# Image-conditioned 7x7 convolution followed by a Fourier-domain mixing branch

A Trainium2 kernel in raw Bass, and a series of changes to it. Each change is traced through the code, then its result is given.

The first stage, `layer0`, overlaps two jobs over 32 steps per image: the convolution of image `b` and the preparation of image `b + 1`. Preparation covers group normalisation, a softmax with its maximum subtracted, and the filters and bias derived from it; the tables `PE_AT` and `DVE_AT` and constants such as `EXP_AT` place each piece at a step of an engine's queue. Padded images and filter bands go through DRAM, return into rings of four slots (`xs` directly, `ws` by way of `bands` and the Pool queue's `expand`), and are multiplied into two PSUM banks that the scalar engine evacuates to `stage`. Semaphores with running counts order everything, several of them raised by an initial credit such as `pe.sem_inc(step_done, XR)`. The later stages `forward`, `mix` and `backward` transform two blocks of 64 channels, mix them per frequency and add the inverse transform to the output.

## The inputs

The reference program's inputs, by name, type and shape:

~~~text
x: float32 [16, 512, 64, 64]
L0_conv_K_w: float32 [49, 512]
L0_conv_K_b: float32 [49]
L0_conv_conv0_w: float32 [512, 512]
L0_conv_conv0_b: float32 [512]
L0_conv_ln_w: float32 [512, 7, 7]
L0_conv_ln_b: float32 [512, 7, 7]
L0_conv_conv1_w: float32 [512, 512]
L0_conv_conv1_b: float32 [512]
L1_conv_weights1: float32 [64, 64, 64, 64]
L1_conv_weights2: float32 [64, 64, 64, 64]
~~~

## The kernel

This version passes the check below. Parts that the changes do not touch are left out, as marked.

~~~python
import numpy as np
from contextlib import ExitStack
import concourse.bass as bass
from concourse import mybir
from concourse.alu_op_type import AluOpType as ALU
F32 = mybir.dt.float32
ACT = mybir.ActivationFunctionType
AX = mybir.AxisListType
P = 128
B, C, H, W = 16, 512, 64, 64
HW = H * W
K = 7
TAPS = K * K
PAD = K // 2
T = C // P
GN_EPS = 1e-5
LN_EPS = 1e-5
GN_CH = 16
EROWS = 8
KBLK = H // EROWS + 1
WP = W + 2 * PAD
ERUN = KBLK * WP
XCH = EROWS * ERUN
COPIES = 4
LOADED = 2
QCH = P // (COPIES * EROWS)
QUADS = P // (QCH * EROWS)
SLOTS = QCH * QUADS
G = C // SLOTS
JQ = 2
BAND = 3 * EROWS - 1
BROW = COPIES * BAND * JQ
WIN = 2 * EROWS * JQ
XR = 4
WR = 4
GH = G // 2
TK = 64
HALF = HW // 2
NB = 512
PE_AT = {0: ["mean"], 1: ["var"], 3: ["logit_bias", "logits0"], 4: ["logits1", "logits2"],
         5: ["logits3"], 6: ["peer_max"], 8: ["total"],
         18: ["taps"], 19: ["conv0"], 20: ["ln_mean"], 21: ["ln_var"], 23: ["conv1"], 24: ["bias_fold"]}
for _n in range(9):
    PE_AT.setdefault(9 + _n, [])[:0] = ([f"gather{2 * _n}"] + ([f"gather{2 * _n + 1}"] if _n < 8 else []))
DVE_AT = {0: ["group_mean"], 1: ["group_var"], 2: ["group_rstd"], 3: ["logit_bias", "logits0"],
          4: ["logits1", "logits2"], 5: ["logits3", "logit_max"], 6: ["peer_max"],
          17: ["normalise"], 18: ["taps"], 19: ["conv0"], 20: ["ln_mean"], 21: ["ln_var"], 22: ["ln_relu"],
          23: ["conv1"]}
for _n in range(8):
    DVE_AT[9 + _n] = ["total"] * (_n == 0) + [f"turned{2 * _n}", f"turned{2 * _n + 1}"]
STATS_AT = 24
XP_AT = {1 + 2 * u: u for u in range(2 * T)}
EXP_AT = 7
ROOT_AT, LN_ROOT_AT = 1, 21
BORDER_AT = {4 + 2 * u: u for u in range(2 * T)}
IMAGE_AT = 18
BAND_AT = 25
BANDS_IN = 27
AHEAD = 2
EXPAND_AHEAD = 3
ETURN_AT = [9, 11, 13, 15]
def layer0(nc, x_in, y_out, xpad, band, kw_t, k_b, c0_t, c0_b, c1_t, c1_b, ln_w, ln_b, consts, batches):
    with ExitStack() as ctx:
        def sb(name, shape):
            return ctx.enter_context(nc.sbuf_tensor(name, shape, F32))
        def sem(name):
            return ctx.enter_context(nc.semaphore(name))
        xt = sb("xt", [P, T, HW])
        xp = sb("xp", [P, EROWS, KBLK, WP])
        z = sb("z", [P, HALF])
        e_t = sb("e_t", [P, 2, NB])
        x_t = sb("x_t", [P, 2, C])
        kw = sb("kw", [P, T, TK])
# ... lines 74 to 117 left out
        def bank(name):
            return ctx.enter_context(nc.psum_tensor(name, [P, NB], F32))
# ... lines 120 to 171 left out
        NCONST = 16 * 17
        RIMS = 7
        block = ctx.enter_context(nc.Block())
        def over_batches(eng, body, peeled=1):
            body(None)
            if batches > peeled:
                with eng.Fori(0, batches - peeled) as b:
                    body(b)
            for b in range(max(batches - peeled, 0), batches):
                body(b)
        def plan(b):
            if b is None:
                return False, 0
            if isinstance(b, int) and b == batches - 1:
                return True, None
            return True, b + 1
        @block.sync
        def _(sp):
# ... lines 190 to 196 left out
            def load_bands(b, h):
                if not (isinstance(b, int) and b == 0):
                    sp.wait_ge(expanded, b * (2 * G) - 2 * G + 2 * GH * (h + 1) + 2)
                    sp.sem_inc(sp_passed, 1)
                sp.wait_ge(band_stored, b * (16 * T) + 16 * T)
                sp.sem_inc(sp_passed, 1)
                for j in range(COPIES):
                    for ch in range(QCH):
                        off = (GH * h * SLOTS + ch) * BROW + j * BAND * JQ
                        row = band[b, off:off + WIN]
                        src = bass.AP(row.tensor, row.offset, [[JQ, EROWS], [QCH * BROW, GH * QUADS], [1, WIN]])
                        p0 = (j * QCH + ch) * EROWS
                        sp.dma_start(bands[p0:p0 + EROWS, GH * QUADS * h:GH * QUADS * (h + 1), :], src
                                     ).then_inc(bands_in[h], 16)
            def load_step(b, g):
                sp.wait_ge(step_done, b * G + g + 1)
                img = xpad[b, g * SLOTS * XCH:(g + 1) * SLOTS * XCH].rearrange("(q p w) -> p q w", q=QUADS, w=ERUN)
                for j in range(LOADED):
                    sp.dma_start(xs[32 * j:32 * j + 32, g % XR, :, 0:ERUN - j], img[:, :, j:ERUN]).then_inc(xs_in[g % XR], 16)
            def store_steps(b, g):
                sp.wait_ge(evacuated, b * G + g + 1 + 2)
                sp.sem_inc(sp_passed, 1)
                s = (g // 2) % 2
                img = y_out[b].rearrange("(s g) (k e) w -> e s g k w", g=G, e=EROWS)
                for e in range(EROWS):
                    sp.dma_start(img[e, :, g - 1:g + 1], stage[e::EROWS, s].rearrange("p g (k w) -> p g k w", w=W)
                                 ).then_inc(stored[s], 16)
            def first_steps(b, g):
                if g == 0:
                    for half in range(2):
                        sp.wait_ge(xp_stored[half], b * (16 * T) + 16 * T)
                load_step(b, g)
            def batch(b, last):
                for g in range(G):
                    if g + XR < G:
                        load_step(b, g + XR)
                    elif not last:
                        first_steps(b + 1, g + XR - G)
                    if g == 2:
                        load_bands(b, 1)
                    if g == BANDS_IN and not last:
                        load_bands(b + 1, 0)
                    if g % 2:
                        store_steps(b, g)
            load_bands(0, 0)
            for g in range(XR):
                first_steps(0, g)
            with sp.Fori(0, batches - 1) as b:
                batch(b, False)
            batch(batches - 1, True)
        @block.gpsimd
        def _(pool):
            nc.gpsimd.memset(xs[:], 0.0).then_inc(xs_clear, 1)
            nc.gpsimd.memset(bandw[:], 0.0).then_inc(xs_clear, 1)
            def load_image(b, u):
                t, part = u // 2, slice(HALF * (u % 2), HALF * (u % 2) + HALF)
                pool.dma_start(xt[:, t, part], x_in[b, t * P:(t + 1) * P].rearrange("c h w -> c (h w)")[:, part]
                               ).then_inc(x_in_s[t], 16)
            def expand(b, g):
                if g % GH == 0:
                    pool.wait_ge(bands_in[g // GH], b * (16 * COPIES * QCH) + 16 * COPIES * QCH)
                pool.wait_ge(step_done, b * G + g + 1 + XR - WR)
                for s in range(2):
                    lo = (1 - s) * EROWS * JQ
                    win = bands[:, QUADS * g:QUADS * (g + 1), lo:lo + WIN // 2]
                    nc.gpsimd.tensor_tensor(ws[:, g % WR, :, s], win.unsqueeze(2).broadcast_to([P, QUADS, QCH, WIN // 2]),
                                            ch_mask[:].unsqueeze(1).unsqueeze(3).broadcast_to([P, QUADS, QCH, WIN // 2]),
                                            ALU.mult).then_inc(expanded, 1)
            def border(b, u):
                t, half = divmod(u, 2)
                pool.wait_ge(s_kws, b + 1)
                if u >= 2:
                    pool.wait_ge(xp_stored[half], b * (16 * T) + 16 * t)
                    pool.sem_inc(pool_passed, 1)
                lo = 4 * half
                rims = [xp[:, lo:lo + 4, :, 0:PAD], xp[:, lo:lo + 4, :, WP - PAD:WP]]
                if half == 0:
                    rims += [xp[:, 0:4, KBLK - 1, PAD:WP - PAD]]
                else:
                    rims += [xp[:, EROWS - PAD:EROWS, 0, PAD:WP - PAD], xp[:, 4:EROWS - PAD, KBLK - 1, PAD:WP - PAD]]
                for rim in rims:
                    nc.gpsimd.tensor_scalar(rim, rim, 0.0, mean[:, t:t + 1], ALU.mult, ALU.add).then_inc(pads_set, 1)
                pool.wait_ge(x_padded, b * (2 * T) + u + 1)
                pool.wait_ge(pads_set, b * (RIMS * T) + RIMS * t + (RIMS if half else 3) + 1)
                dst = xpad[b].rearrange("(g s h w) -> h s g w", g=G, s=SLOTS, h=2)[half, 4 * t:4 * t + 4]
                pool.dma_start(dst, xp[:, lo:lo + 4].rearrange("p e k w -> p (e k w)")).then_inc(xp_stored[half], 16)
            def prep_at(b, g):
                if g in BORDER_AT:
                    border(b, BORDER_AT[g])
                if IMAGE_AT <= g < IMAGE_AT + 2 * T and not (isinstance(b, int) and b == batches - 1):
                    if g == IMAGE_AT:
                        pool.wait_ge(pe_step["xturn"], 32 * b + 32)
                        pool.wait_ge(x_padded, b * (2 * T) + 2 * T)
                    load_image(b + 1, g - IMAGE_AT)
                if g == BAND_AT:
                    pool.wait_ge(s_band, b + 1)
                    for t in range(T):
                        dst = band[b].rearrange("(g s w) -> s g w", g=G, s=SLOTS)[4 * t:4 * t + 4]
                        pool.dma_start(dst, bandw[:, t].rearrange("p j u q -> p (j u q)")).then_inc(band_stored, 16)
            def body(b):
                conv, a = plan(b)
                for g in range(G):
                    if conv and g + EXPAND_AHEAD < G:
                        expand(b, g + EXPAND_AHEAD)
                    elif a is not None and g + EXPAND_AHEAD >= G:
                        expand(a, g + EXPAND_AHEAD - G)
                    if a is not None:
                        prep_at(a, g)
            pool.sem_inc(expanded, 2)
            nc.gpsimd.memset(xp[:], 0.0).then_inc(pads_set, 1)
            pool.wait_ge(pads_set, 1)
            for u in range(2 * T):
                load_image(0, u)
            over_batches(pool, body, peeled=2)
        @block.scalar
        def _(act):
            act.wait_ge(consts_in, NCONST)
            act.sem_inc(evacuated, 2)
            for s in range(2):
                act.sem_inc(stored[s], 16)
            def pad_copy(b, u):
                t, half = divmod(u, 2)
                act.wait_ge(x_in_s[t], b * 32 + 32)
                if u >= 2 or not (isinstance(b, int) and b == 0):
                    act.wait_ge(xp_stored[half], b * (16 * T) + 16 * t)
                src = xt[:, t, :].rearrange("p (k h w) -> p h k w", h=EROWS, w=W)
                for lo, hi, k in ((0, 4, 0),) if half == 0 else ((4, EROWS - PAD, 0), (EROWS - PAD, EROWS, 1)):
                    rows = src[:, 0:EROWS - PAD] if k == 0 else src[:, EROWS - PAD:EROWS]
                    rows = rows[:, ::-1][:, lo - (EROWS - PAD) * k:hi - (EROWS - PAD) * k]
                    ins = nc.scalar.copy(xp[:, lo:hi, k:k + KBLK - 1, PAD:PAD + W], rows)
                ins.then_inc(x_padded, 1)
            def evacuate(b, g):
                s = (g // 2) % 2
                act.wait_ge(step_done, b * G + g + 1 + XR)
                if g == 0:
                    act.wait_ge(pe_step["cbias"], b + 1)
                    act.wait_ge(evacuated, b * G + 2)
                    nc.scalar.copy(cbias[:], bias_ps[:, 0:G]).then_inc(cbias_set, 1)
                    act.wait_ge(cbias_set, b + 1)
                if g % 2 == 0:
                    act.wait_ge(stored[s], b * (16 * EROWS * G // 4) + 16 * EROWS * (g // 4) + 16)
                nc.scalar.activation(stage[:, s, g % 2, :], conv_ps[g % 2][:], ACT.Identity,
                                     bias=cbias[:, g:g + 1]).then_inc(evacuated, 1)
            def prep_at(b, g):
                if g in XP_AT:
                    pad_copy(b, XP_AT[g])
                if g == ROOT_AT:
                    act.wait_ge(s_var, b + 1)
                    nc.scalar.activation(root[:], var[:], ACT.Sqrt).then_inc(act_root, 1)
                if g == EXP_AT:
                    act.wait_ge(s_nzmax, b + 1)
                    nc.scalar.activation(z[:], z[:], ACT.Exp, bias=nzmax[:, 0:1], accum_out=esum[:, 0:1]).then_inc(act_exp, 1)
                if g in ETURN_AT:
                    r = ETURN_AT.index(g)
                    act.wait_ge(pe_step["eturn"], 4 * b + r + 1)
                    if r >= 2:
                        act.wait_ge(pe_step["taps"], b * 16 + 4 * (r - 1))
                    nc.scalar.copy(e_t[:, r % 2, :], eturn_ps[:]).then_inc(act_eturn, 1)
                if g == LN_ROOT_AT:
                    act.wait_ge(s_lnvar, b + 1)
                    nc.scalar.activation(ln_s[:, 3:4], ln_s[:, 2:3], ACT.Sqrt).then_inc(act_root, 1)
            def body(b):
                conv, a = plan(b)
                for g in range(G):
                    if conv:
                        evacuate(b, g)
                    if a is not None:
                        prep_at(a, g)
            over_batches(act, body)
            for s in range(2):
                act.wait_ge(stored[s], batches * 16 * EROWS * G // 4 + 16)
        @block.vector
        def _(dve):
# ... lines 370 to 372 left out
            n = [0]
            base = [0]
            def done(ins):
                ins.then_inc(dve_step, 1)
                n[0] += 1
            def settle():
                dve.wait_ge(dve_step, base[0] + n[0])
            def shift(b, g):
                half = LOADED * QCH * EROWS
                dve.wait_ge(xs_in[g % XR], b * (16 * LOADED * G // XR) + 16 * LOADED * (g // XR + 1))
                v.tensor_copy(xs[half:2 * half, g % XR, :, 0:ERUN - LOADED], xs[0:half, g % XR, :, LOADED:ERUN]
                              ).then_inc(shifted, 1)
            def stats_of(b, i):
                t, k = divmod(i, HW // NB)
                if k == 0:
                    dve.wait_ge(x_in_s[t], b * 32 + 32)
                done(v.bn_stats(stats[:, t, k, :], xt[:, t, k * NB:(k + 1) * NB]))
            def stats_end(b):
                settle()
                dve.sem_inc(passed, 1)
                for t in range(T):
                    done(v.bn_aggr(mv[:, t, :], stats[:, t].rearrange("p i s -> p (i s)")))
                settle()
                dve.sem_inc(s_stat, 1)
            def group_mean(b):
                dve.wait_ge(pe_step["mean"], b + 1)
                dve.wait_ge(pads_set, RIMS * T * b + 1)
                done(v.tensor_copy(mean[:], mean_ps))
                settle()
                done(v.tensor_tensor(dev[:], mv[:, :, 0], mean[:], ALU.subtract))
                settle()
                done(v.tensor_tensor(dev[:], dev[:], dev[:], ALU.mult))
                settle()
                v.tensor_tensor(dev[:], dev[:], mv[:, :, 1], ALU.add).then_inc(s_dev, 1)
            def group_var(b):
                dve.wait_ge(pe_step["var"], b + 1)
                v.tensor_scalar(var[:], var_ps, GN_EPS, None, ALU.add).then_inc(s_var, 1)
            def group_rstd(b):
                dve.wait_ge(act_root, 2 * b + 1)
                done(v.reciprocal(rstd[:], root[:]))
                settle()
                done(v.tensor_tensor(newt[:], rstd[:], rstd[:], ALU.mult))
# ... lines 415 to 422 left out
                for t in range(T):
                    done(v.tensor_scalar(kws[:, t, :], kw[:, t, :], rstd[:, t:t + 1], None, ALU.mult))
                settle()
                dve.sem_inc(s_kws, 1)
            def logit_bias(b):
                dve.wait_ge(pe_step["zbias"], b + 1)
                done(v.tensor_tensor(zbias[:], kb2[:], zb_ps, ALU.subtract))
                settle()
            def logits(b, i):
                dve.wait_ge(pe_step["logits"], 4 * b + i + 1)
                v.tensor_scalar(z[:, i * NB:(i + 1) * NB], turn_ps[i % 2][:], zbias[:, 0:1], None, ALU.add).then_inc(s_z, 1)
            def logit_max(b):
                dve.wait_ge(s_z, 4 * b + 4)
                v.tensor_reduce(zmax[:], z[:], AX.X, ALU.max).then_inc(s_zmax, 1)
            def peer_max(b):
                dve.wait_ge(pe_step["peer"], b + 1)
                done(v.tensor_tensor(nzmax[:], zmax[:], peer_ps, ALU.max))
                settle()
                v.tensor_scalar(nzmax[:], nzmax[:], -1.0, None, ALU.mult).then_inc(s_nzmax, 1)
            def total(b):
                dve.wait_ge(pe_step["total"], b + 1)
                v.reciprocal(rsum[:], tot_ps).then_inc(s_rsum, 1)
            def turned(b, k):
                for i in (2 * k, 2 * k + 1):
                    dve.wait_ge(pe_step["xturn"], 32 * b + i + 1)
                    if k:
                        dve.wait_ge(pe_step["taps"], 16 * b + k)
                    v.tensor_copy(x_t[:, i % 2, :], turn_ps[i % 2][:]).then_inc(s_xt, 1)
            def normalise(b):
                dve.wait_ge(pe_step["taps"], 16 * b + 16)
                dve.wait_ge(s_rsum, b + 1)
                v.tensor_scalar(taps_n[:], taps_ps[:], rsum[:, 0:1], None, ALU.mult).then_inc(s_tapsn, 1)
            def taps(b):
                dve.wait_ge(pe_step["fold"], b + 1)
# ... lines 457 to 478 left out
            def ln_var(b):
                dve.wait_ge(pe_step["lnv"], b + 1)
                v.tensor_scalar(ln_s[:, 2:3], lnv_ps, LN_EPS, None, ALU.add).then_inc(s_lnvar, 1)
            def ln_relu(b):
                dve.wait_ge(act_root, 2 * b + 2)
# ... lines 484 to 499 left out
                settle()
                v.tensor_scalar(fil0[:], fil0[:], 0.0, None, ALU.max).then_inc(s_relu, 1)
            def conv1(b):
                dve.wait_ge(pe_step["conv1"], b + 1)
# ... lines 504 to 524 left out
                dve.sem_inc(s_fmask, 1)
            pieces = {f.__name__: f for f in (group_mean, group_var, group_rstd, logit_bias, logit_max, peer_max, total,
                                              normalise, taps, conv0, ln_mean, ln_var, ln_relu, conv1)}
            for i in range(4):
# ... lines 529 to 533 left out
            def body(b):
                conv, a = plan(b)
                if a is None:
                    more = False
                else:
                    more = not (isinstance(a, int) and a == batches - 1)
                    n[0], base[0] = 0, a * DVE_STEPS + chunks + T
                for g in range(G):
                    if conv and g + AHEAD < G:
                        shift(b, g + AHEAD)
                    elif a is not None and g + AHEAD >= G:
                        shift(a, g + AHEAD - G)
                    if a is not None:
                        for name in DVE_AT.get(g, ()):
                            pieces[name](a)
                    if more and g >= STATS_AT:
                        for i in range(per_step):
                            stats_of(a + 1, per_step * (g - STATS_AT) + i)
                        if g == G - 1:
                            stats_end(a + 1)
                if more:
                    assert n[0] == DVE_STEPS, n
            for i in range(chunks):
                stats_of(0, i)
            stats_end(0)
            over_batches(dve, body, peeled=2)
        @block.tensor
        def _(pe):
            mm = nc.tensor.matmul
            pe.wait_ge(consts_in, NCONST)
            pe.sem_inc(step_done, XR)
            def conv_step(b, g, s):
                if s == 0:
                    pe.wait_ge(shifted, b * G + g + 1)
                    pe.wait_ge(expanded, b * (2 * G) + 2 * g + 2 + 2)
                    pe.wait_ge(evacuated, b * G + g + 1)
                out = conv_ps[g % 2]
                for jq in range(JQ):
                    for q in range(QUADS):
                        lhs = ws[:, g % WR, q, s].rearrange("p c (e q) -> p (c e) q", q=JQ)[:, :, jq]
                        rhs = xs[:, g % XR, q, :].rearrange("p (k w) -> p k w", w=WP)[
                            :, s:s + KBLK - 1, COPIES * jq:COPIES * jq + W]
                        ins = mm(out[32 * q:32 * q + 32, :], lhs, rhs, start=s == 0 and jq == 0, stop=s == 1 and jq == JQ - 1)
                if s == 1:
                    ins.then_inc(step_done, 1)
            def mean_(b):
                pe.wait_ge(s_stat, b + 1)
                mm(mean_ps, group_avg[:], mv[:, :, 0], start=True, stop=True).then_inc(pe_step["mean"], 1)
            def var_(b):
                pe.wait_ge(s_dev, b + 1)
                mm(var_ps, group_avg[:], dev[:], start=True, stop=True).then_inc(pe_step["var"], 1)
            def logit_bias(b):
                pe.wait_ge(s_kws, b + 1)
                for h in range(2):
                    for t in range(T):
                        ins = mm(zb_ps[TK * h:TK * h + TK], kws[:, t, :], mean[:, t:t + 1], start=t == 0, stop=t == T - 1)
                ins.then_inc(pe_step["zbias"], 1)
            def logits(b, i):
                if i >= 2:
                    pe.wait_ge(s_z, 4 * b + i - 1)
                else:
                    pe.wait_ge(s_xt, 32 * b)
                for t in range(T):
                    for h in range(2):
                        ins = mm(turn_ps[i % 2][TK * h:TK * h + TK, :], kws[:, t, :],
                                 xt[:, t, HALF * h + NB * i:HALF * h + NB * (i + 1)], start=t == 0, stop=t == T - 1)
                ins.then_inc(pe_step["logits"], 1)
            def peer_max(b):
                pe.wait_ge(s_zmax, b + 1)
                mm(peer_ps, peer[:], zmax[:], start=True, stop=True).then_inc(pe_step["peer"], 1)
            def total(b):
                pe.wait_ge(act_exp, b + 1)
                mm(tot_ps, both[:], esum[:], start=True, stop=True).then_inc(pe_step["total"], 1)
            def gather(b, i):
                if i < 16 and i % 4 == 0:
                    if i:
                        pe.wait_ge(act_eturn, 4 * b + i // 4)
# ... lines 611 to 623 left out
                if i:
# ... lines 625 to 629 left out
                    for h in range(2):
                        pe.wait_ge(s_xt, 32 * b + 2 * k + h + 1)
                        lhs = e_t[:, (k // 4) % 2, (k % 4) * P + TK * h:(k % 4) * P + TK * h + TK]
                        ins = mm(taps_ps[TK * h:TK * h + TK, :], lhs, x_t[:, h, :], start=k == 0, stop=k == 15)
                    ins.then_inc(pe_step["taps"], 1)
            def taps(b):
                pe.wait_ge(s_tapsn, b + 1)
                for t in range(T):
                    ins = mm(fil_ps[:, t, :], taps_n[:, t * P:(t + 1) * P], fold[:], start=t == 0, stop=t == T - 1,
                             skip_group_check=True)
                ins.then_inc(pe_step["fold"], 1)
            def dense(b, weights, src, dst, ready, signal):
                pe.wait_ge(ready, b + 1)
                for o in range(T):
                    for t in range(T):
                        ins = mm(dst[:, o, :], weights[:, t, o * P:(o + 1) * P], src[:, t, :], start=t == 0, stop=t == T - 1)
                ins.then_inc(signal, 1)
            def ln_mean(b):
                pe.wait_ge(s_fmv, b + 1)
                mm(lnm_ps, all_avg[:], fmv[:, 0:1], start=True, stop=True).then_inc(pe_step["lnm"], 1)
            def ln_var(b):
                pe.wait_ge(s_lndev, b + 1)
                mm(lnv_ps, all_avg[:], ln_s[:, 1:2], start=True, stop=True).then_inc(pe_step["lnv"], 1)
            def bias_fold(b):
                pe.wait_ge(s_fmask, b + 1)
                if not (isinstance(b, int) and b == 0):
                    pe.wait_ge(cbias_set, b)
                for t in range(T):
                    ins = mm(bias_ps[:, 0:G], slot_sel[:, t, :], fmask[:, t, :], start=t == 0, stop=t == T - 1)
                ins.then_inc(pe_step["cbias"], 1)
            steps = {"mean": mean_, "var": var_, "logit_bias": logit_bias, "peer_max": peer_max, "total": total,
                     "taps": taps, "ln_mean": ln_mean, "ln_var": ln_var, "bias_fold": bias_fold,
                     "conv0": lambda b: dense(b, c0, fil, fil2_ps, s_fil, pe_step["conv0"]),
                     "conv1": lambda b: dense(b, c1, fil0, fil_ps, s_relu, pe_step["conv1"])}
            for i in range(4):
                steps[f"logits{i}"] = lambda b, i=i: logits(b, i)
            for i in range(17):
                steps[f"gather{i}"] = lambda b, i=i: gather(b, i)
            def body(b):
                conv, a = plan(b)
                for g in range(G):
                    work = PE_AT.get(g, ()) if a is not None else ()
                    if conv:
                        conv_step(b, g, 0)
                    for name in work[:-1]:
                        steps[name](a)
                    if conv:
                        conv_step(b, g, 1)
                    for name in work[-1:]:
                        steps[name](a)
            over_batches(pe, body)
DVE_STEPS = 84
def layer0_constants():
    i = np.arange(P)
    f = np.float32
    group_avg = (i[:, None] // GN_CH == i[None] // GN_CH).astype(f) / f(GN_CH)
    peer = (i[:, None] == (i[None] + TK) % P).astype(f)
    fold = np.zeros((P, TAPS), f)
    for h in range(2):
        fold[TK * h + np.arange(TAPS), np.arange(TAPS)] = 1
    slot_sel = np.zeros((P, T, P), f)
    for t in range(T):
        slot_sel[:, t, :] = (4 * t + i[:, None] // G == i[None] // EROWS)
    step_mask = (i[:, None] % G == np.arange(G)[None]).astype(f)
    ident = np.eye(P, dtype=f)
    ch_mask = (i[:, None] // EROWS % QCH == np.arange(QCH)[None]).astype(f)
    return {"ch_mask": ch_mask, "ident": ident, "group_avg": group_avg, "all_avg": np.full((P, P), 1 / P, f), "peer": peer,
            "both": ident + peer, "fold": fold, "slot_sel": slot_sel, "step_mask": step_mask}
def layer0_layouts(K_w, K_b, c0_w, c0_b, ln_w, ln_b, c1_w, c1_b):
    def taps(a):
        return a.reshape(*a.shape[:-1], K, K)[..., ::-1, :].reshape(a.shape)
    def rows(a):
        return np.ascontiguousarray(a.reshape(T, P, -1).transpose(1, 0, 2))
# ... lines 703 to 709 left out
FCH = 64
HALFK = H // 2 + 1
SGRP = FCH // GN_CH
RI = 2
SPEC = W * RI
KQ = 16
def forward(nc, y_out, spec, consts, batches):
    with ExitStack() as ctx:
        def sb(name, shape):
            return ctx.enter_context(nc.sbuf_tensor(name, shape, F32))
        def sem(name):
            return ctx.enter_context(nc.semaphore(name))
# ... lines 722 to 735 left out
        h_ps = [ctx.enter_context(nc.psum_tensor(f"h_ps{i}", [P, NB], F32)) for i in range(2)]
        w_ps = [ctx.enter_context(nc.psum_tensor(f"w_ps{i}", [P, NB], F32)) for i in range(2)]
        s_ps = ctx.enter_context(nc.psum_tensor("s_ps", [P, NB], F32))
# ... lines 739 to 751 left out
        NH = FCH // 4
        NW = HALFK // 3
        STEPS = 20
        block = ctx.enter_context(nc.Block())
        def pairs(eng, body):
            with eng.Fori(0, batches // 2) as i:
                for k in range(2):
                    body(2 * i + k, k, 2 * i)
# ... lines 760 to 763 left out
            def body(b, k, b0):
                sp.wait_ge(img_used, b + 1)
                for blk in range(2):
                    lo = blk * (C - FCH)
                    sp.dma_start(img[FCH * blk:FCH * (blk + 1), k], y_out[b, lo:lo + FCH].rearrange("c h w -> h c w")
                                 ).then_inc(img_in[k], 16)
            pairs(sp, body)
        @block.gpsimd
        def _(pool):
            def body(b, k, b0):
                pool.wait_ge(xh_done, b * NW + NW + 2)
                pool.dma_start(spec[:, :, b, :].rearrange("k c s -> c k s"), xh[:, k]).then_inc(spec_out, 16)
                pool.wait_ge(spec_out, b * 16 + 16)
                pool.sem_inc(spec_free, 1)
            pairs(pool, body)
        @block.vector
        def _(dve):
            v = nc.vector
            counts = []
            def body(b, k, b0):
                n = [0]
                def done(ins):
                    ins.then_inc(dve_step, 1)
                    n[0] += 1
                def settle():
                    dve.wait_ge(dve_step, b * STEPS + n[0])
# ... lines 790 to 809 left out
                dve.wait_ge(pe_var, b + 1)
                v.tensor_scalar(var[:], s_ps[:, SGRP:2 * SGRP], GN_EPS, None, ALU.add).then_inc(s_var, 1)
                dve.wait_ge(s_root, b + 1)
                dve.wait_ge(s_norm, b * SGRP + 1)
# ... lines 814 to 843 left out
            def body(b, k, b0):
                act.wait_ge(s_var, b + 1)
                nc.scalar.activation(root[:], var[:], ACT.Sqrt).then_inc(s_root, 1)
                for i in range(NH):
                    act.wait_ge(h_done, b * NH + i + 1)
                    if i == 0:
                        act.wait_ge(w_done, b0 * NW + 1)
                    src = h_ps[i % 2][:, 0:4 * 2 * HALFK].rearrange("p (c g k) -> p c g k", c=4, g=2)
                    nc.scalar.copy(zh[:, k, :, 4 * i:4 * i + 4, :].rearrange("p g c k -> p c g k"), src).then_inc(zh_done, 1)
            pairs(act, body)
        @block.tensor
        def _(pe):
# ... lines 856 to 858 left out
            def body(b, k, b0):
                pe.wait_ge(s_stat, b + 1)
                mm(s_ps[:, 0:SGRP], half_avg[:], mv[:, :, 0], start=True, stop=True).then_inc(pe_mean, 1)
                pe.wait_ge(s_dev, b + 1)
                mm(s_ps[:, SGRP:2 * SGRP], half_avg[:], dev[:], start=True, stop=True).then_inc(pe_var, 1)
                pe.wait_ge(s_norm, b * SGRP + SGRP + 1)
                for i in range(NH):
                    pe.wait_ge(zh_done, b * NH + i + 1)
                    for c in range(4):
                        for r in range(RI):
                            ins = mm(h_ps[i % 2][FCH * r:FCH * r + FCH, 2 * HALFK * c:2 * HALFK * (c + 1)],
                                     img[:, k, 4 * i + c, :], fh[:, r, :], start=True, stop=True)
                    ins.then_inc(h_done, 1)
                pe.wait_ge(h_done, b * NH + NH)
                pe.sem_inc(img_used, 1)
                pe.wait_ge(zh_done, b * NH + NH + 2)
                for i in range(NW):
                    pe.wait_ge(xh_done, b * NW + i + 1)
                    for j in range(3):
                        lhs = zh[:, k].rearrange("p g c k -> p (g c) k")[:, :, 3 * i + j]
                        ins = mm(w_ps[(k * NW + i) % 2][:, SPEC * j:SPEC * (j + 1)], lhs, fw[:], start=True, stop=True)
                    ins.then_inc(w_done, 1)
            pe.sem_inc(w_done, 1)
            pairs(pe, body)
def mix(nc, w1, w2, spec, mixed, cols, consts, batches):
    with ExitStack() as ctx:
        def sb(name, shape):
            return ctx.enter_context(nc.sbuf_tensor(name, shape, F32))
        def sem(name):
            return ctx.enter_context(nc.semaphore(name))
# ... lines 889 to 897 left out
        m_ps = [ctx.enter_context(nc.psum_tensor(f"m_ps{i}", [P, NB], F32)) for i in range(2)]
        c_ps = [ctx.enter_context(nc.psum_tensor(f"c_ps{i}", [P, NB], F32)) for i in range(2)]
# ... lines 900 to 915 left out
        NC = batches * P // NB
        RB = RI * batches
        block = ctx.enter_context(nc.Block())
        def frequencies(eng, body):
            body(0, 0, 1, True)
            with eng.Fori(0, HALFK // 4) as i:
                for j in range(4):
                    body(4 * i + 1 + j, (1 + j) % 2, j // 2, j % 2 == 0)
        @block.sync
        def _(sp):
# ... lines 926 to 935 left out
            def load_spec(kx, par):
                sp.dma_start(xk[:, par], spec[kx].rearrange("c b (k r) -> c b k r", r=RI)).then_inc(xk_in[par], 16)
            def load_mixed(kx):
                sp.dma_start(yt[:], mixed[kx].rearrange("s b c -> s (b c)")).then_inc(yt_in, 16)
# ... lines 940 to 942 left out
            with sp.Fori(0, HALFK // 4 - 1) as i:
                for j in range(4):
# ... lines 945 to 949 left out
                    load_spec(kx + 1, j % 2)
                    sp.wait_ge(y_out, kx * 128)
                    sp.sem_inc(passed, 1)
                    sp.wait_ge(c_done, kx * NC)
                    load_mixed(kx - 1)
            for kx in range(HALFK - 4, HALFK + 1):
# ... lines 956 to 958 left out
                if kx + 1 < HALFK:
                    sp.wait_ge(turned, kx)
                    load_spec(kx + 1, (kx + 1) % 2)
                sp.wait_ge(y_out, kx * 128)
                sp.sem_inc(passed, 1)
                sp.wait_ge(c_done, kx * NC)
# ... lines 965 to 970 left out
            def body(kx, par, ring, first):
                a_row, b_row = (0, 1) if first else (1, 0)
                a, bb = rows_a[:, ring], rows_b[:, ring]
                if isinstance(kx, int):
                    dve.wait_ge(w0_in, 32)
                    bb, b_row = a, 0
                elif first:
                    dve.wait_ge(w_in[ring], 16 * (kx - 1 - 2 * ring) + 64)
                a = a[:, :, W * a_row:W * (a_row + 1)]
                bb = bb[:, :, W * b_row:W * (b_row + 1)]
                for i in range(W // KQ):
                    dve.wait_ge(mixed_done, 4 * kx + i + 3)
                    for blk in range(2):
                        part = slice(FCH * blk, FCH * (blk + 1))
                        out = even[part, i % 2, :, FCH * blk:FCH * (blk + 1)].rearrange("p k o -> p o k")
                        top = W - KQ * i
                        if i == 0:
                            v.tensor_tensor(out[:, :, 0:1], a[part, :, 0:1], bb[part, :, 0:1], ALU.add).then_inc(even_parts, 1)
                            v.tensor_tensor(out[:, :, 1:KQ], a[part, :, 1:KQ], bb[part, :, W - KQ + 1:W][:, :, ::-1], ALU.add
                                            ).then_inc(even_parts, 1)
                        else:
                            v.tensor_tensor(out, a[part, :, KQ * i:KQ * (i + 1)], bb[part, :, top - KQ + 1:top + 1][:, :, ::-1],
                                            ALU.add).then_inc(even_parts, 1)
                    dve.wait_ge(even_parts, 10 * kx + 2 * i + 4)
                    dve.sem_inc(even_done, 1)
            frequencies(dve, body)
        @block.scalar
        def _(act):
            act.sem_inc(y_copied, 2)
            act.sem_inc(c_copied, 2)
            def turn(kx, par):
                act.wait_ge(xk_in[par], (kx - par) * 8 + 16)
                act.wait_ge(mixed_done, 4 * kx)
                nc.scalar.copy(xr[:, par], xk[:, par].rearrange("p b k r -> p k r b")).then_inc(turned, 1)
            def mix_out(kx):
                for i in range(4):
                    act.wait_ge(mixed_done, 4 * kx + i + 1 + 4)
                    if i == 0:
                        act.wait_ge(y_out, kx * 128)
                    nc.scalar.copy(yk[:, 4 * i:4 * i + 4].rearrange("p s c -> p (s c)"), m_ps[i % 2][:]
                                   ).then_inc(y_copied, 1)
                act.wait_ge(y_copied, 4 * kx + 4 + 2)
                dst = mixed[kx].rearrange("(s q r) b c -> q r b s c", q=4, r=RI)
                for q in range(4):
                    for r in range(RI):
                        p0 = q * 32 + r * batches
                        act.dma_start(dst[q, r], yk[p0:p0 + batches]).then_inc(y_out, 16)
            def inverse_out(kx):
                for i in range(NC):
# ... lines 1020 to 1045 left out
        def _(pe):
# ... lines 1047 to 1063 left out
            def inverse(kx):
                pe.wait_ge(yt_in, 16 * kx + 16)
                for i in range(NC):
                    pe.wait_ge(c_copied, kx * NC + i + 1)
                    mm(c_ps[i % 2][:], gw[:], yt[:, NB * i:NB * (i + 1)], start=True, stop=True).then_inc(c_done, 1)
            products(0, 0)
            with pe.Fori(0, HALFK // 2) as i:
# ... lines 1071 to 1074 left out
def backward(nc, y_out, cols, consts, batches):
    with ExitStack() as ctx:
        def sb(name, shape):
            return ctx.enter_context(nc.sbuf_tensor(name, shape, F32))
        def sem(name):
            return ctx.enter_context(nc.semaphore(name))
# ... lines 1081 to 1083 left out
        ps = [ctx.enter_context(nc.psum_tensor(f"d_ps{i}", [P, NB], F32)) for i in range(4)]
# ... lines 1085 to 1090 left out
        ND = W // 2 // 4
        block = ctx.enter_context(nc.Block())
        def pairs(eng, body):
            with eng.Fori(0, batches // 2) as i:
                for k in range(2):
                    body(2 * i + k, k, 2 * i)
# ... lines 1097 to 1101 left out
            def body(b, k, b0):
                src = cols[:, 0:H, b, :].rearrange("(u v) r c -> v r u c", v=2)
                for v in range(2):
                    if v == 0:
                        sp.wait_ge(added, b * ND - ND + 4 + 2 * ND)
                    sp.dma_start(zb[H * v:H * (v + 1), k], src[v]).then_inc(zb_in[k], 16)
                sp.wait_ge(outs[k], b0 * 16 + 16)
                for blk in range(2):
                    lo = blk * (C - FCH)
                    sp.dma_start(xb[FCH * blk:FCH * (blk + 1), k], y_out[b, lo:lo + FCH].rearrange("c h w -> c (h w)")
                                 ).then_inc(xb_in[k], 16)
# ... lines 1113 to 1116 left out
            def body(b, k, b0):
                pe.wait_ge(zb_in[k], b0 * 16 + 32)
                for i in range(ND):
                    pe.wait_ge(added, b * ND + i + 1 + 2 * ND)
                    for j in range(4):
                        ins = nc.tensor.matmul(ps[i % 4][:, P * j:P * (j + 1)], zb[:, k, 4 * i + j, :], gh[:], start=True, stop=True)
                    ins.then_inc(d_done, 1)
# ... lines 1124 to 1127 left out
            def body(b, k, b0):
                dve.wait_ge(xb_in[k], b0 * 16 + 32)
                img = xb[:, k].rearrange("p (h w) -> p w h", w=W)
                for i in range(ND):
                    dve.wait_ge(d_done, b * ND + i + 1)
                    cols_ = img[:, 8 * i:8 * i + 8, :]
                    nc.vector.tensor_tensor(cols_, ps[i % 4][:].rearrange("p (w h) -> p w h", w=8), cols_, ALU.add).then_inc(added, 1)
# ... lines 1135 to 1137 left out
            def body(b, k, b0):
                act.wait_ge(added, b * ND + ND + 4 + 2 * ND)
                for blk in range(2):
                    lo = blk * (C - FCH)
                    act.dma_start(y_out[b, lo:lo + FCH].rearrange("c h w -> c (h w)"), xb[FCH * blk:FCH * (blk + 1), k]
                                  ).then_inc(outs[k], 16)
# ... lines 1144 to 1172 left out
def build(nc, ap, out, consts):
    def scratch(name, shape):
        return nc.dram_tensor(name, shape, F32).ap()
# ... lines 1176 to 1183 left out
_OUT = ((B, C, H, W), "float32")
def kernel(x, L0_conv_K_w, L0_conv_K_b, L0_conv_conv0_w, L0_conv_conv0_b, L0_conv_ln_w, L0_conv_ln_b,
# ... lines 1186 to 1196 left out
    ap = {n[3:]: nc.dram_tensor(n, a.shape, F32, kind="ExternalInput").ap() for n, a in arrays.items()}
    out = nc.dram_tensor("out", _OUT[0], F32, kind="ExternalOutput").ap()
# ... lines 1199 to 1202 left out
~~~

## The check

Each version is built for the chip and then run in the instruction-level simulator with its race detector on. The run must end, and the outputs must be finite and agree with the reference within bounds. A version can fail by a data race (a PSUM bank conflict among them), a semaphore race, a deadlock, NaN or inf, wrong values, a read of memory that it has not written, or a refusal by the build. The simulator fills memory that was never written with NaN and refuses most reads of bytes that still belong to an earlier tile.

## Change 1, to the kernel above

~~~diff
--- before.py
+++ after.py
@@ -385,7 +385,7 @@
             def stats_of(b, i):
                 t, k = divmod(i, HW // NB)
                 if k == 0:
-                    dve.wait_ge(x_in_s[t], b * 32 + 32)
+                    dve.wait_ge(x_in_s[t], b * 16 + 16)
                 done(v.bn_stats(stats[:, t, k, :], xt[:, t, k * NB:(k + 1) * NB]))
             def stats_end(b):
                 settle()
@@ -396,7 +396,7 @@
                 dve.sem_inc(s_stat, 1)
             def group_mean(b):
                 dve.wait_ge(pe_step["mean"], b + 1)
-                dve.wait_ge(pads_set, RIMS * T * b + 1)
+                dve.wait_ge(pads_set, 4 * T * b + 1)
                 done(v.tensor_copy(mean[:], mean_ps))
                 settle()
                 done(v.tensor_tensor(dev[:], mv[:, :, 0], mean[:], ALU.subtract))
~~~

The change lowers two wait thresholds on the vector queue: `stats_of` waits for `x_in_s[t]` at `b * 16 + 16`, and `group_mean` waits for `pads_set` at `4 * T * b + 1`. Two things are to be checked: whether both halves of `xt[:, t]` for image `b` have landed before `bn_stats` reads them, and whether the previous image's `border` instructions have all read `mean` before `tensor_copy` overwrites it.

`load_image` runs twice per `t`. Each half of `xt[:, t]` is one Pool DMA with an increment of 16 on `x_in_s[t]`, so an image adds 32. `stats_of` waits only at `k == 0`, and that wait covers eight `bn_stats`; those with `k` from 4 to 7 read columns 2048 to 4095, the second DMA's half. For image 0 the threshold is now 16, with both DMAs in flight. The Trainium skill's page "DMA: Bandwidth & Descriptors" says that a DMA's engines post their +1 independently. The count 16 can therefore come from the first DMA, the second, or parts of both, so the wait on `x_in_s[0]` proves neither half landed. For image 1 the threshold is 32, which image 0 already supplied.

`border` issues 3 + 4 rims per `t`, 28 per image, after one memset. For image 1, 17 covers only 16 of the 28 reads of `mean`. These are ordered elsewhere: `group_mean(b + 1)` follows `shift(b, 2)`, whose load follows the `xp_stored` waits, and the last store waits for `pads_set` at `28 * b + 29`. The lowered `x_in_s` wait alone breaks the version.

Verdict: it fails with a semaphore race.

Result: the version failed with a semaphore race.

~~~text
SemaphoreRace: DVE (I-2822) waits for semaphore $101 x_loaded0 >= 16, which can be met by Pool (I-1664) (incremented it to 16) and also by Pool (I-1665) (incremented it to 32): on hardware the wait may pass after either.
~~~

## Change 2, to the kernel above

~~~diff
--- before.py
+++ after.py
@@ -43,19 +43,19 @@
 for _n in range(9):
     PE_AT.setdefault(9 + _n, [])[:0] = ([f"gather{2 * _n}"] + ([f"gather{2 * _n + 1}"] if _n < 8 else []))
 DVE_AT = {0: ["group_mean"], 1: ["group_var"], 2: ["group_rstd"], 3: ["logit_bias", "logits0"],
-          4: ["logits1", "logits2"], 5: ["logits3", "logit_max"], 6: ["peer_max"],
+          4: ["logits1", "logits2"], 5: ["logits3", "logit_max"], 7: ["peer_max"],
           17: ["normalise"], 18: ["taps"], 19: ["conv0"], 20: ["ln_mean"], 21: ["ln_var"], 22: ["ln_relu"],
           23: ["conv1"]}
 for _n in range(8):
     DVE_AT[9 + _n] = ["total"] * (_n == 0) + [f"turned{2 * _n}", f"turned{2 * _n + 1}"]
 STATS_AT = 24
 XP_AT = {1 + 2 * u: u for u in range(2 * T)}
-EXP_AT = 7
+EXP_AT = 8
 ROOT_AT, LN_ROOT_AT = 1, 21
 BORDER_AT = {4 + 2 * u: u for u in range(2 * T)}
 IMAGE_AT = 18
 BAND_AT = 25
-BANDS_IN = 27
+BANDS_IN = 28
 AHEAD = 2
 EXPAND_AHEAD = 3
 ETURN_AT = [9, 11, 13, 15]
@@ -213,34 +213,16 @@
                 img = xpad[b, g * SLOTS * XCH:(g + 1) * SLOTS * XCH].rearrange("(q p w) -> p q w", q=QUADS, w=ERUN)
                 for j in range(LOADED):
                     sp.dma_start(xs[32 * j:32 * j + 32, g % XR, :, 0:ERUN - j], img[:, :, j:ERUN]).then_inc(xs_in[g % XR], 16)
-            def store_steps(b, g):
-                sp.wait_ge(evacuated, b * G + g + 1 + 2)
-                sp.sem_inc(sp_passed, 1)
-                s = (g // 2) % 2
-                img = y_out[b].rearrange("(s g) (k e) w -> e s g k w", g=G, e=EROWS)
-                for e in range(EROWS):
-                    sp.dma_start(img[e, :, g - 1:g + 1], stage[e::EROWS, s].rearrange("p g (k w) -> p g k w", w=W)
-                                 ).then_inc(stored[s], 16)
-            def first_steps(b, g):
-                if g == 0:
-                    for half in range(2):
-                        sp.wait_ge(xp_stored[half], b * (16 * T) + 16 * T)
-                load_step(b, g)
             def batch(b, last):
+                for half in range(2):
+                    sp.wait_ge(xp_stored[half], b * (16 * T) + 16 * T)
                 for g in range(G):
-                    if g + XR < G:
-                        load_step(b, g + XR)
-                    elif not last:
-                        first_steps(b + 1, g + XR - G)
-                    if g == 2:
+                    load_step(b, g)
+                    if g == XR - 1:
                         load_bands(b, 1)
                     if g == BANDS_IN and not last:
                         load_bands(b + 1, 0)
-                    if g % 2:
-                        store_steps(b, g)
             load_bands(0, 0)
-            for g in range(XR):
-                first_steps(0, g)
             with sp.Fori(0, batches - 1) as b:
                 batch(b, False)
             batch(batches - 1, True)
@@ -330,13 +312,18 @@
                 act.wait_ge(step_done, b * G + g + 1 + XR)
                 if g == 0:
                     act.wait_ge(pe_step["cbias"], b + 1)
-                    act.wait_ge(evacuated, b * G + 2)
                     nc.scalar.copy(cbias[:], bias_ps[:, 0:G]).then_inc(cbias_set, 1)
                     act.wait_ge(cbias_set, b + 1)
                 if g % 2 == 0:
                     act.wait_ge(stored[s], b * (16 * EROWS * G // 4) + 16 * EROWS * (g // 4) + 16)
                 nc.scalar.activation(stage[:, s, g % 2, :], conv_ps[g % 2][:], ACT.Identity,
                                      bias=cbias[:, g:g + 1]).then_inc(evacuated, 1)
+                if g % 2:
+                    act.wait_ge(evacuated, b * G + g + 1 + 2)
+                    img = y_out[b].rearrange("(s g) (k e) w -> e s g k w", g=G, e=EROWS)
+                    for e in range(EROWS):
+                        act.dma_start(img[e, :, g - 1:g + 1], stage[e::EROWS, s].rearrange("p g (k w) -> p g k w", w=W)
+                                      ).then_inc(stored[s], 16)
             def prep_at(b, g):
                 if g in XP_AT:
                     pad_copy(b, XP_AT[g])
~~~

The change issues output stores from the scalar queue, drops `first_steps` and the `evacuated` wait before the `cbias` copy, and moves the vector `peer_max`, `EXP_AT` and `BANDS_IN` one step later. Two things are to be checked: whether every activation reading the old `cbias` has completed before it is overwritten, and whether the waits in `load_step`, `load_bands`, `peer_max`, `total` and the exponential form no cycle.

`evacuated` starts at 2 and each activation adds 1, so activation `g` of image `b` brings it to `b * 32 + g + 3`. On odd steps the scalar queue waits for exactly that before its eight stores. At `g` = 31 the wait is `b * 32 + 34`, which covers all 32 readers of `cbias`. The next image's copy into `cbias` follows on the same queue, so no read is open when it writes.

`load_step(b, g)` needs step `g - 4` done. `load_bands(b, 1)` needs the previous image's expands. `load_bands(b + 1, 0)`, now after `load_step(b, 28)`, needs expands 0 to 15 and the Pool store at step 25; the `expand(b, 28)` ahead of that store waits for step 24, and no table entry lies past step 24. Loads 29 to 31 feed none of these.

Tensor `peer_max` runs at step 6, vector `peer_max` at 7, the exponential at 8. Tensor `total`, alone in step 8, follows `conv_step(b, 8, 1)`, so `step_done` releases `evacuate(b, 8)` before `total` blocks on `act_exp`. `total` also precedes `gather0` at step 9. No cycle closes.

Verdict: it passes the check.

Result: the version passed the check.

## Change 3, on top of change 2

~~~diff
--- before.py
+++ after.py
@@ -50,7 +50,7 @@
     DVE_AT[9 + _n] = ["total"] * (_n == 0) + [f"turned{2 * _n}", f"turned{2 * _n + 1}"]
 STATS_AT = 24
 XP_AT = {1 + 2 * u: u for u in range(2 * T)}
-EXP_AT = 8
+EXP_AT = 7
 ROOT_AT, LN_ROOT_AT = 1, 21
 BORDER_AT = {4 + 2 * u: u for u in range(2 * T)}
 IMAGE_AT = 18
~~~

The change sets `EXP_AT` back from 8 to 7, so the scalar queue runs the exponential in the same step as the vector queue's `peer_max`. Two things are to be checked: whether `s_nzmax` can reach `b + 1` without work queued behind the exponential, and whether `evacuated` has by then been raised far enough for the conv steps that `load_step` and `shift` depend on through `step_done`.

`s_nzmax` is raised by vector `peer_max` at step 7, which waits for the tensor `peer_max` of step 6. That matmul waits for `s_zmax` from `logit_max` at vector step 5. Scalar work in this chain is `ROOT_AT` at step 1 and evacuations, all ahead of the exponential. The Pool expand for conv step 6 runs at Pool step 3, before any `border`. The scalar queue's own `pad_copy` at step 7 needs the `border` of Pool step 6, whose `x_padded` count comes from scalar steps 1 and 3. So `s_nzmax` needs nothing queued behind the exponential.

When the exponential waits, activations 0 to 7 have been issued and waited for, and `evacuated` is `2 + 32 * b + 8`. Conv step `g` asks for `32 * b + g + 1`, so steps through 9 are released. Vector `peer_max` follows `shift(b, 9)`, whose load asks for `step_done` of `32 * b + 10`; four are initial credit, so steps 0 to 5 suffice. Tensor `total` at step 8 still waits for `act_exp` before `gather0` reads `z`. Both places hold.

Verdict: it passes the check.

Result: the version passed the check.
